# A change to a kernel

A Trainium2 kernel in raw Bass. Each change is traced through the code before it is run; then its result is given, and at the end why.

## The inputs

From the reference program:

~~~python
kernel_name = 'mk_adaln_d2_jaxref_r8_752cd1'
~~~

The reference program's inputs, by name, type and shape:

~~~text
L0_attn_x: float32 [4, 256, 256]
L0_attn_Wq: float32 [256, 2048]
L0_attn_Wk: float32 [256, 2048]
L0_attn_Wv: float32 [256, 2048]
L0_attn_Wz: float32 [256, 2048]
L0_attn_Wa: float32 [256, 16]
L0_attn_Wb: float32 [256, 16]
L0_attn_conv_q_w: float32 [2048, 4]
L0_attn_conv_k_w: float32 [2048, 4]
L0_attn_conv_v_w: float32 [2048, 4]
L0_attn_norm_w: float32 [2048]
L0_attn_Wout: float32 [2048, 256]
L0_ffn_lut: float32 [16]
L0_ffn_gate_idx: int32 [688, 256]
L0_ffn_up_idx: int32 [688, 256]
L0_ffn_down_idx: int32 [256, 688]
L0_c: float32 [4, 256]
L0_wmod: float32 [256, 1536]
L1_attn_wq_codes: float32 [256, 2048]
L1_attn_wq_scales: float32 [8, 2048]
L1_attn_bq: float32 [2048]
L1_attn_wk_codes: float32 [256, 2048]
L1_attn_wk_scales: float32 [8, 2048]
L1_attn_bk: float32 [2048]
L1_attn_wv_codes: float32 [256, 2048]
L1_attn_wv_scales: float32 [8, 2048]
L1_attn_bv: float32 [2048]
L1_attn_wo_codes: float32 [2048, 256]
L1_attn_wo_scales: float32 [64, 256]
L1_attn_bo: float32 [256]
L1_ffn_norm_w: float32 [256]
L1_ffn_gate_w: float32 [32, 256]
L1_ffn_w13: float32 [32, 256, 256]
L1_ffn_w2: float32 [32, 128, 256]
L1_ffn_shared_gate_w: float32 [256, 128]
L1_ffn_shared_up_w: float32 [256, 128]
L1_ffn_shared_down_w: float32 [128, 256]
L1_c: float32 [4, 256]
L1_wmod: float32 [256, 1536]
~~~

## The kernel

This version passes the check below. Parts that the changes do not touch are left out, as marked.

~~~python
from contextlib import ExitStack
import concourse.bass as bass
from concourse import mybir
ALU = mybir.AluOpType
ACT = mybir.ActivationFunctionType
AX = mybir.AxisListType
F32 = mybir.dt.float32
I32 = mybir.dt.int32
U32 = mybir.dt.uint32
P = 128
B, S, D = 4, 256, 256
T = B * S
KC = D // P
NT = T // P
H, HD, TAPS = 16, 128, 4
PAD = TAPS - 1
BAND = T + B * PAD
INTER, LUT = 688, 16
MT = -(-INTER // P)
# ... lines 20 to 25 stand in the diff
EW = 3 * D
# ... lines 27 to 33 stand in the diff
    ctx = ExitStack()
    named = {}
    def sg(name):
        if name not in named:
            named[name] = ctx.enter_context(nc.semaphore(name))
# ... lines 39 to 45 stand in the diff
        return ctx.enter_context(nc.sbuf_tensor(name, [P, cols], dt))[:, :]
    with ctx:
        psum = ctx.enter_context(nc.psum_tensor("psum", [P, 8 * 512], F32))[:, :]
        def bank(i, n=512):
            return psum[:, i * 512:i * 512 + n]
        x_t, h_t, G = sb("x_t", KC * T), sb("h_t", KC * T), sb("G", H * T)
        cst, par_in = sb("cst", C_ALL), sb("par_in", M_ALL)
        lut_w = sb("lut_w", LUTC)
        ident, ones, inv_d = cst[:, C_ID:C_ID + P], cst[:, C_ONE:C_ONE + P], cst[:, C_INV:C_INV + P]
# ... lines 55 to 66 stand in the diff
        stat, rstd, neg_half = few(NT), few(NT), few(2 * NT)
        ct = [few(KC * B), few(KC * B)]
# ... lines 69 to 78 stand in the diff
            for n in sizes:
                v.append(arena[:, o:o + n])
                o += n
# ... lines 82 to 97 stand in the diff
            T, T, T, T, T, T, 512, 512, 4 * 512, QKV, QKV, QKV, QKV, QKV, QKV, H * D, H * D)
        q_sb, k_sb, v_sb, prob, code, scl, w1 = [q0, q1], [k0, k1], [v0, v1], [p0, p1], [code0, code1], [scl0, scl1], [w10, w11]
        (xr, we0, we1, cb0, cb1, sg0, sg1, aa0, aa1, ov, code_t, oh, lg, ex, mk, eqs, pos, tot, m8, mi, mif) = carve(
# ... lines 101 to 107 stand in the diff
            return v.rearrange("p (b s) -> p b s", b=B)
        def by_tile(v, n=P):
            return v.rearrange("p (i t) -> p i t", t=n)
        def over_cols(v, n):
            return v.unsqueeze(2).broadcast_to([P, v.shape[1], n])
        def over_tiles(v, n):
            return v.unsqueeze(1).broadcast_to([P, n, v.shape[1]])
# ... lines 115 to 117 left out
        SA, CA, GA, SB_, CB, GB = range(6)
        block = ctx.enter_context(nc.Block())
        def mean_pe(pe, tag):
            for n in range(2):
                for k in range(KC):
# ... lines 123 to 135 stand in the diff
                i = nc.tensor.matmul(bank(4 + n), ones, ln_b[:, n * 512:n * 512 + 512], start=True, stop=True)
            i.then_inc(norm(tag, "spread")[0], 1)
        def square_act(act, tag, src, ready):
            act.wait_ge(*norm(*ready))
            nc.scalar.activation(ln_sq, src, ACT.Square).then_inc(norm(tag, "sq")[0], 1)
        def centre_dve(dve, tag):
            dve.wait_ge(*norm(tag, "mean"))
            for k in range(KC):
# ... lines 144 to 151 stand in the diff
                .then_inc(norm(tag, "diag")[0], 1)
        def rstd_pool(pool, tag):
            pool.wait_ge(*norm(tag, "stat"))
            nc.gpsimd.tensor_tensor(rstd, stat, neg_half[:, 0:NT], ALU.pow).then_inc(norm(tag, "rstd")[0], 1)
        def modulate_dve(dve, tag, l, w_shift, w_scale):
            dve.wait_ge(*norm(tag, "spread"))
            for k in range(KC):
                i = nc.vector.tensor_tensor(chunk(ln_c, k), chunk(ln_c, k), psum[:, 4 * 512:4 * 512 + T], ALU.mult)
            i.then_inc(norm(tag, "scaled")[0], 1)
            dve.wait_ge(*norm(tag, "scaled"))
            for k in range(KC):
                for b in range(B):
                    c = slice(k * T + b * S, k * T + b * S + S)
                    i = nc.vector.tensor_scalar(h_t[:, c], ln_c[:, c], modv(l, w_scale, k, b), modv(l, w_shift, k, b),
                                                ALU.mult, ALU.add)
            i.then_inc(norm(tag, "out")[0], 1)
        def layer_norm_dve(dve, tag, l, w_shift, w_scale):
            centre_dve(dve, tag)
            stat_dve(dve, tag, 1e-5)
            diag_dve(dve, tag)
            modulate_dve(dve, tag, l, w_shift, w_scale)
        def layer_norm_pe(pe, tag):
            mean_pe(pe, tag)
            var_pe(pe, tag)
            spread_pe(pe, tag)
# ... lines 177 to 185 left out
        def slot(i):
            return psum[:, i * T:i * T + T]
# ... lines 188 to 206 left out
        def since(h, n):
            return not isinstance(h, int) or h >= n
        def evens(h):
            return min(h + 1, H) if isinstance(h, int) else h + 1
        @block.sync
# ... lines 212 to 251 stand in the diff
                turn(2 * i, i, 0, True)
# ... lines 253 to 261 stand in the diff
                sp.dma_start(code[par], a["qkv_codes"][h]).then_inc(sg(f"a1_w{par}"), 16)
# ... lines 263 to 271 left out
            with sp.Fori(0, H // 2 - 1) as i:
                for par in range(2):
                    sp.wait_ge(sg("a1_wmul"), 2 * i + par + 1)
# ... lines 275 to 290 stand in the diff
            load_e(NE - 1, 0)
            for k in range(KC):
                sp.wait_ge(sg("y_out"), k + 1)
                sp.dma_start(out[:, k * T:(k + 1) * T], chunk(x_t, k)).then_inc(sg("out_written"), 16)
# ... lines 295 to 302 stand in the diff
                        i = nc.tensor.matmul(bank(6 + l)[:, f * B:f * B + B],
                                             wmod[l][:, k * 6 * D + f * P:k * 6 * D + f * P + P],
                                             ct[l][:, k * B:k * B + B], start=(k == 0), stop=(k == KC - 1))
# ... lines 306 to 312 stand in the diff
                for k in range(KC):
# ... lines 314 to 329 left out
            def turn(h, hh, par, st):
                def w(j, k):
                    return wh[par][:, (j * KC + k) * P:(j * KC + k) * P + P]
                if 1 in st:
                    pe.wait_ge(sg(f"a0_w{par}"), 16 * (hh + 1))
                    if since(h, 1):
                        pe.wait_ge(sg("a0_silu_v"), h)
# ... lines 337 to 342 stand in the diff
                    for i in range(NT):
                        t = nc.tensor.transpose(s_block(i), sz[par][:, i * P:i * P + P], ident)
                    t.then_inc(sg("a0_gT"), 1)
                if 1 in st:
# ... lines 347 to 359 stand in the diff
                    for i in range(NT):
# ... lines 361 to 378 left out
                if 1 in st:
                    for j, s in enumerate("qk"):
                        pe.wait_ge(sg("a0_sq_" + s), h + 1)
# ... lines 382 to 389 stand in the diff
                    pe.wait_ge(sg("a0_v_tok"), h)
                    pe.wait_ge(sg("a0_silu_z"), evens(h))
# ... lines 392 to 399 left out
                    m.then_inc(sg("a0_o"), 1)
# ... lines 401 to 407 stand in the diff
                        for h in range(H):
# ... lines 409 to 412 left out
            spread_pe(pe, "r0")
# ... lines 414 to 420 stand in the diff
                for o in range(KC):
# ... lines 422 to 425 left out
            for m in range(MT):
# ... lines 427 to 429 left out
                project(slot(0), lambda k: lut_w[:, k * INTER + m * P:k * INTER + m * P + r], r).then_inc(sg("f_g"), 1)
# ... lines 431 to 523 left out
            nc.tensor.matmul(bank(2)[:, 0:NT * E], ones, mk, start=True, stop=True).then_inc(sg("moe_count"), 1)
            pe.wait_ge(sg("moe_oh"), 1)
            for t in range(NT):
                i = nc.tensor.matmul(bank(3)[0:1, 0:E], tok_id[:, t:t + 1], oh[:, t * E:t * E + E], start=(t == 0), stop=(t == NT - 1))
# ... lines 528 to 540 stand in the diff
                    for n in range(2):
                        for k in range(KC):
# ... lines 543 to 549 stand in the diff
                        i = nc.tensor.matmul(bank(4 + 2 * m + n), we[par][:, 2 * D + m * P:2 * D + m * P + P],
                                             aa[par][:, n * 512:n * 512 + 512], start=first, stop=last, skip_group_check=True)
# ... lines 552 to 566 stand in the diff
            for l in range(2):
                nc.scalar.activation(ct[l], ct[l], ACT.Silu).then_inc(sg("silu_c"), 1)
# ... lines 569 to 571 left out
            nc.scalar.activation(b_sb, psum[0:H, 2 * 512:2 * 512 + T], ACT.Copy).then_inc(sg("b_sb"), 1)
            def turn(h, hh, par, st):
                def cw(w, j):
                    return par_in[:, bass.ds(M_CW + (w * H + h) * TAPS + j, 1)]
                def silu_and_tap(w, s, dst):
# ... lines 577 to 584 left out
                            act.wait_ge(sg("a0_vT"), h - 1)
# ... lines 586 to 591 stand in the diff
                    if not since(h, 1):
# ... lines 593 to 595 left out
                if 3 in st:
                    act.wait_ge(sg("a0_gT"), h - 1)
                    nc.scalar.activation(G[:, bass.ds((h - 2) * T, T)], psum[:, 4 * 512:4 * 512 + T], ACT.Copy,
                                         scale=par_in[:, bass.ds(M_NW + h - 2, 1)]).then_inc(sg("a0_gT_sb"), 1)
                if 1 in st:
                    silu_and_tap(1, "k", ck)
                    silu_and_tap(2, "v", cv[par])
                    for s in "qk":
# ... lines 604 to 606 left out
                        nc.scalar.activation(sqr[s], c_[s], ACT.Square).then_inc(sg("a0_sq_" + s), 1)
# ... lines 608 to 610 left out
                    nc.scalar.activation(sz[par], slot(1), ACT.Silu).then_inc(sg("a0_silu_z"), 1)
                    act.wait_ge(sg("a0_ab"), h + 1)
                    nc.scalar.activation(gate, gate, ACT.Tanh, scale=0.5).then_inc(sg("a0_tanh"), 1)
                if 2 in st:
# ... lines 615 to 625 stand in the diff
            square_act(act, "n1", ln_c, ("n1", "centred"))
            for m in range(MT):
# ... lines 628 to 631 left out
                nc.scalar.activation(gsb[0:r, :], slot(0)[0:r, :], ACT.Silu).then_inc(sg("f_silu"), 1)
            square_act(act, "n2", ln_c, ("n2", "centred"))
            def turn1(h, hh, par, st):
                old = 1 - par
                def expo(b):
# ... lines 637 to 642 left out
                    for i in range(2):
                        e = nc.scalar.activation(prob[b % 2][:, i * S:i * S + S], bank(4 + b % 2)[:, i * S:i * S + S], ACT.Exp,
                                                 bias=nmax[:, 2 * b + i:2 * b + i + 1], scale=SCALE,
                                                 accum_out=rsum[:, 2 * b + i:2 * b + i + 1])
# ... lines 647 to 678 left out
            def expert(e, par):
# ... lines 680 to 682 left out
                nc.scalar.activation(sgl[par], slot(0), ACT.Silu).then_inc(sg("moe_silu"), 1)
# ... lines 684 to 687 left out
                expert(2 * i + 1, 1)
# ... lines 689 to 695 stand in the diff
                nc.vector.tensor_copy(mod[l], bank(6 + l)[:, 0:6 * n]).then_inc(done, 1)
# ... lines 697 to 713 left out
                i.then_inc(done, 1)
# ... lines 715 to 726 stand in the diff
                    for j in range(1, TAPS):
                        if j > 1:
                            dve.wait_ge(sg("a0_conv_" + s), 3 * h + j - 1)
                        nc.vector.scalar_tensor_tensor(by_batch(dst), by_batch(u[s])[:, :, j:j + S],
# ... lines 731 to 786 stand in the diff
                i = nc.vector.tensor_tensor(chunk(ln_c, k), slot(k), rb, ALU.mult)
# ... lines 788 to 927 left out
            dve.wait_ge(sg("moe_down"), NE)
            nc.vector.tensor_tensor(ln_c, psum[:, 4 * 512:8 * 512], h_t, ALU.add).then_inc(sg("y3"), 1)
            dve.wait_ge(sg("y3"), 1)
            residual_dve(dve, "y_out", 1, GB, ln_c)
# ... lines 932 to 943 stand in the diff
            def turn(h, hh, par, st):
                def blocks(t):
                    return by_tile(t[:, 0:T])
                def seams(t):
# ... lines 948 to 963 stand in the diff
                    pool.wait_ge(sg("a0_b"), 16 * (h + 1))
                    nc.gpsimd.tensor_tensor(seams(gate), by_batch(gate[:, 0:T])[:, :, P:P + PAD],
                                            over_cols(a_head.rearrange("p (b j) -> p b j", j=2)[:, :, 0], PAD),
                                            ALU.mult).then_inc(sg("a0_ab_seam"), 1)
                    pool.wait_ge(sg("a0_ab_seam"), h + 1)
                    nc.gpsimd.tensor_tensor(blocks(gate), blocks(gate), over_cols(a_head, P), ALU.mult).then_inc(sg("a0_ab"), 1)
                    for j, s in enumerate("qk"):
                        pool.wait_ge(sg("a0_conv_" + s), 3 * h + 3)
                        if since(h, 1):
# ... lines 973 to 1010 stand in the diff
            rstd_pool(pool, "n2")
            def weights(h, par, hh):
                pool.wait_ge(sg(f"a1_w{par}"), 80 * (hh + 1))
                if since(h, 2):
                    pool.wait_ge(sg("a1_v"), h - 1)
                nc.gpsimd.tensor_tensor(w1[par], code[par], scl[par], ALU.mult).then_inc(sg("a1_wmul"), 1)
# ... lines 1017 to 1028 left out
def kernel(**inputs):
# ... lines 1030 to 1033 left out
    def rows(w):
        return np.ascontiguousarray(w.reshape(-1, P, w.shape[1]).transpose(1, 0, 2)).reshape(P, -1)
    def heads(ws):
        return np.ascontiguousarray(np.stack([w.reshape(KC, P, H, HD) for w in ws]).transpose(3, 2, 0, 1, 4)).reshape(H, P, -1)
# ... lines 1038 to 1040 left out
    d_, s_ = np.arange(P), np.arange(S)
# ... lines 1042 to 1044 left out
    seam_lag = P + np.arange(PAD)[None, :] - d_[:, None]
    cst = np.concatenate([
# ... lines 1047 to 1053 stand in the diff
    down = np.zeros((MT * P, D), np.int32)
# ... lines 1055 to 1062 left out
    arrays = {
# ... lines 1064 to 1067 left out
        "par_in": np.concatenate(
            [x[f"L0_attn_conv_{j}_w"].reshape(H, P, TAPS).transpose(1, 0, 2).reshape(P, -1) for j in "qkv"]
            + [per_head(x["L0_attn_norm_w"]), rows(x["L0_attn_Wa"]), rows(x["L0_attn_Wb"])]
# ... lines 1071 to 1077 stand in the diff
        "qkv_scales": np.ascontiguousarray(qkv_scales.transpose(3, 2, 0, 1, 4)).reshape(H, 4, QKV),
# ... lines 1079 to 1092 left out
~~~

## The check

Each version is built for the chip and then run in the instruction-level simulator with its race detector on. The run must end, and the outputs must be finite and agree with the reference within bounds. A version can fail by a data race, a semaphore race, a deadlock, NaN or inf, wrong values, a read of memory that it has not written, or a refusal by the build. The simulator fills memory that was never written with NaN and refuses most reads of bytes that still belong to an earlier tile.

## Change 1, to the kernel above

~~~diff
--- before.py
+++ after.py
@@ -20,6 +20,8 @@
 UPC = KC * INTER
 LUTC = 2 * UPC + MT * D
 LW = LUTC // H
+LTURN = LUT // 2
+LPRE = 4 * LW
 E, TOPK, CAP = 32, 4, 256
 NE = E + 1
 QKV = 3 * KC * P
@@ -27,7 +29,8 @@
 SCALE = float(HD) ** -0.5
 assert LW * H == LUTC and HD == P
 C_ID, C_ONE, C_INV, C_STRICT, C_MASK, C_SEAM, C_COS, C_SIN, C_IOTA, C_TOK = 0, 128, 256, 384, 512, 640, 643, 899, 1155, 1187
-C_ALL = 1195
+C_SEL = 1195
+C_ALL = C_SEL + 4 * NT - 1
 M_CW, M_NW, M_WA, M_WB, M_BQKV, M_BO, M_RMS, M_GW = 0, 192, 208, 240, 272, 320, 322, 324
 M_ALL = 324 + KC * E
 def build(nc, a, out, b_rows, code_rows):
@@ -39,7 +42,7 @@
         return named[name]
     def norm(tag, step):
         order = [t for t in ("n0", "r0", "n1", "n2", "n3", "n4")
-                 if t not in {"mean": "r0 n4", "centred": "r0 n4", "scaled": "r0 n4", "out": "r0 n4", "sq": "r0", "var": "r0"}
+                 if t not in {"mean": "r0 n4", "centred": "r0 n4", "scaled": "r0 n4", "out": "r0 n4", "sq": "r0", "var": "r0", "rows": "r0", "rows_sb": "r0"}
                  .get(step, "").split()]
         return sg("norm_" + step), order.index(tag) + 1
     def sb(name, cols, dt=F32):
@@ -55,12 +58,12 @@
         strict, mask, seam = cst[:, C_STRICT:C_STRICT + P], cst[:, C_MASK:C_MASK + P], cst[:, C_SEAM:C_SEAM + PAD]
         cos_t, sin_t = cst[:, C_COS:C_COS + S], cst[:, C_SIN:C_SIN + S]
         iota_e, tok_id = cst[:, C_IOTA:C_IOTA + E], cst[:, C_TOK:C_TOK + NT]
-        small = sb("small", 560)
+        small = sb("small", 680)
         used = [0]
         def few(n):
             v = small[:, used[0]:used[0] + n]
             used[0] += n
-            assert used[0] <= 560
+            assert used[0] <= 640
             return v
         mod = [few(6 * KC * B), few(6 * KC * B)]
         msgn, mabs = few(6 * KC * B), few(6 * KC * B)
@@ -69,10 +72,11 @@
         a_tok, a_head = few(H * NT), few(NT)
         ssq_s, rqk0, rqk1 = few(2 * NT), few(2 * NT), few(2 * NT)
         rqk = [rqk0, rqk1]
+        ss_all = few(H * NT)
         nmax, rsum, rinv = few(8), few(8), few(8)
         lut = few(LUT)
         a_star = few(2)
-        ARENA = 26256
+        ARENA = 25472
         arena = sb("arena", ARENA)
         def carve(*sizes, base=0):
             o, v = base, []
@@ -82,16 +86,19 @@
             assert o <= ARENA, o
             return v
         UW = B * (S + PAD)
-        (uq, uk, uv, cq, ck, cv0, cv1, swq, swk, qr, kr, sqq, sqk, sz0, sz1, gate, gm, A, v_tok, on, sqon, ssacc,
-         wh0, wh1, lidx, lt0, lt1, lacc) = carve(
-            UW, UW, UW, T, T, T, T, T, T, T, T, T, T, T, T, BAND, BAND, BAND, T, T, T, T,
-            4 * KC * P, 4 * KC * P, LW, LW, LW, LW)
+        (uq, uk, uv, cq, ck, cv0, cv1, swq, swk, qr, kr, sqq, sqk, sz0, sz1, gate, gm, A, v_tok, junk,
+         wh0, wh1, lidx, lt_all, lacc, rows_sb) = carve(
+            UW, UW, UW, T, T, T, T, T, T, T, T, T, T, T, T, BAND, BAND, BAND, T, T,
+            4 * KC * P, 4 * KC * P, LW, LTURN * LW, LW, P)
         u, c_ = {"q": uq, "k": uk, "v": uv}, {"q": cq, "k": ck}
         sw, rot, sqr = {"q": swq, "k": swk}, {"q": qr, "k": kr}, {"q": sqq, "k": sqk}
-        cv, sz, wh, lt = [cv0, cv1], [sz0, sz1], [wh0, wh1], [lt0, lt1]
+        cv, sz, wh = [cv0, cv1], [sz0, sz1], [wh0, wh1]
+        lt = [lt_all[:, j * LW:j * LW + LW] for j in range(LTURN)]
         lidx_i = lidx.bitcast(I32)
         wmod = [G[:, 0:KC * 6 * D], G[:, KC * 6 * D:2 * KC * 6 * D]]
         b_sb = G[0:H, 2 * KC * 6 * D:2 * KC * 6 * D + T]
+        (pre_idx, pre_tmp) = carve(LPRE, LUT * LPRE, base=5 * T)
+        (post_idx, post_tmp) = carve(LPRE, LPRE, base=9 * T + H * D)
         ln_c, ln_sq, ln_b, wout, rb, gsb, hsb0, hsb1 = carve(KC * T, KC * T, T, H * D, T, T, T, T)
         hsb = [hsb0, hsb1]
         (q0, q1, k0, k1, v0, v1, p0, p1, pt_all, code0, code1, scl0, scl1, w10, w11, wo_c, wo_s) = carve(
@@ -101,7 +108,7 @@
             KC * T, EW, EW, T, T, T, T, T, T, T, T, NT * E, NT * E, NT * E, NT * E, NT * E, NT * E, NT * E,
             NT * 8, NT * 8, NT * 8, base=5 * T)
         we, code_b, sgl, aa = [we0, we1], [cb0, cb1], [sg0, sg1], [aa0, aa1]
-        t_star = small[0:1, 520:520 + NE].bitcast(I32)
+        t_star = small[0:1, 640:640 + NE].bitcast(I32)
         def chunk(t, k):
             return t[:, k * T:(k + 1) * T]
         def by_batch(v):
@@ -123,13 +130,18 @@
                     i = nc.tensor.matmul(bank(n), inv_d, x_t[:, k * T + n * 512:k * T + n * 512 + 512],
                                          start=(k == 0), stop=(k == KC - 1))
             i.then_inc(norm(tag, "mean")[0], 1)
+        def select(i):
+            return cst[:, C_SEL + 2 * NT - 1 - i:C_SEL + 4 * NT - 1 - i]
         def var_pe(pe, tag):
             pe.wait_ge(*norm(tag, "sq"))
             for t in range(NT):
                 for k in range(KC):
-                    i = nc.tensor.matmul(bank(2)[:, t:t + 1], ln_sq[:, k * T + t * P:k * T + t * P + P], inv_d[:, 0:1],
-                                         start=(k == 0), stop=(k == KC - 1))
-            i.then_inc(norm(tag, "var")[0], 1)
+                    i = nc.tensor.matmul(bank(2)[0:2 * NT, 0:P], select(t), ln_sq[:, k * T + t * P:k * T + t * P + P],
+                                         start=(t == 0 and k == 0), stop=(t == NT - 1 and k == KC - 1))
+            i.then_inc(norm(tag, "rows")[0], 1)
+            pe.wait_ge(*norm(tag, "rows_sb"))
+            nc.tensor.transpose(bank(3)[:, 0:2 * NT], ln_b[0:2 * NT, 0:P], ident[0:2 * NT, 0:2 * NT])\
+                .then_inc(norm(tag, "var")[0], 1)
         def spread_pe(pe, tag):
             pe.wait_ge(*norm(tag, "diag"))
             for n in range(2):
@@ -144,8 +156,10 @@
                 i = nc.vector.tensor_tensor(chunk(ln_c, k), chunk(x_t, k), psum[:, 0:T], ALU.subtract)
             i.then_inc(norm(tag, "centred")[0], 1)
         def stat_dve(dve, tag, eps):
+            dve.wait_ge(*norm(tag, "rows"))
+            nc.vector.tensor_copy(ln_b[0:2 * NT, 0:P], bank(2)[0:2 * NT, 0:P]).then_inc(norm(tag, "rows_sb")[0], 1)
             dve.wait_ge(*norm(tag, "var"))
-            nc.vector.tensor_scalar(stat, bank(2)[:, 0:NT], eps, None, ALU.add).then_inc(norm(tag, "stat")[0], 1)
+            nc.vector.tensor_scalar(stat, bank(3)[:, 0:NT], 1.0 / D, eps, ALU.mult, ALU.add).then_inc(norm(tag, "stat")[0], 1)
         def diag_dve(dve, tag):
             dve.wait_ge(*norm(tag, "rstd"))
             nc.vector.tensor_tensor(by_tile(ln_b), over_tiles(ident, NT), over_cols(rstd, P), ALU.mult)\
@@ -212,40 +226,42 @@
         def _(sp):
             sp.dma_start(ct[0], a["c0"]).then_inc(sg("in_c"), 16)
             sp.dma_start(ct[1], a["c1"]).then_inc(sg("in_c"), 16)
+            sp.dma_start(x_t, a["x"]).then_inc(sg("in_x"), 16)
             sp.dma_start(cst, a["cst"]).then_inc(sg("in_cst"), 16)
-            sp.dma_start(x_t, a["x"]).then_inc(sg("in_x"), 16)
             sp.dma_start(wmod[0], a["wmod0"]).then_inc(sg("in_wmod0"), 16)
             sp.dma_start(wmod[1], a["wmod1"]).then_inc(sg("in_wmod1"), 16)
             sp.dma_start(par_in, a["par_in"]).then_inc(sg("in_par"), 16)
             sp.dma_start(lut, a["lut"].broadcast_to([P, LUT])).then_inc(sg("in_lut"), 16)
+            sp.dma_start(pre_idx.bitcast(I32), a["idx_pre"]).then_inc(sg("idx_pre"), 16)
+            sp.wait_ge(*norm("n0", "out"))
+            sp.wait_ge(sg("lut_pre"), LUT - 1)
             sp.dma_start(lidx_i, a["idx"][0]).then_inc(sg("a0_idx"), 16)
-            sp.wait_ge(*norm("n0", "out"))
             for par in range(2):
                 sp.dma_start(wh[par], a["w_qkvz"][par]).then_inc(sg(f"a0_w{par}"), 16)
             sp.wait_ge(sg("b_sb"), 1)
             sp.dma_start(b_rows, b_sb).then_inc(sg("b_rows"), 16)
             sp.wait_ge(sg("b_rows"), 16)
-            def lut_out(h):
-                sp.wait_ge(sg("a0_lut_add"), LUT * (h + 1))
-                sp.dma_start(lut_w[:, bass.ds(h * LW, LW)], lacc).then_inc(sg("a0_lut_out"), 16)
+            def lut_out(h, hh):
+                sp.wait_ge(sg("a0_lut_add"), LTURN * (h + 1))
+                sp.dma_start(lut_w[:, bass.ds(LPRE + hh * LW, LW)], lacc).then_inc(sg("a0_lut_out"), 16)
             def turn(h, hh, par, ahead):
                 if since(h, 1):
-                    for s in "qk":
-                        sp.wait_ge(sg("a0_rope_" + s), 2 * h)
-                    sp.wait_ge(sg("a0_gm"), 4 * (h - 1) + 2)
+                    sp.wait_ge(sg("a0_gm"), h)
                 sp.dma_start(gate[:, 0:T], b_rows[bass.ds(h, 1), :].broadcast_to([P, T])).then_inc(sg("a0_b"), 16)
-                if since(h, 1):
-                    lut_out(h - 1)
                 for s in "qk":
+                    if since(h, 1):
+                        sp.wait_ge(sg("a0_rope_" + s), h)
                     sp.wait_ge(sg("a0_conv_" + s), 3 * h + 3)
                     sp.dma_start(sw[s][0:64, :], c_[s][64:128, :]).then_inc(sg("a0_sw_" + s), 16)
                     sp.dma_start(sw[s][64:128, :], c_[s][0:64, :]).then_inc(sg("a0_sw_" + s), 16)
                 if ahead:
                     sp.wait_ge(sg("a0_z"), h + 1)
                     sp.dma_start(wh[par], a["w_qkvz"][h + 2]).then_inc(sg(f"a0_w{par}"), 16)
-                if ahead or par == 0:
-                    sp.wait_ge(sg("a0_lut_tmp"), LUT * (h + 1))
-                    sp.dma_start(lidx_i, a["idx"][h + 1]).then_inc(sg("a0_idx"), 16)
+                if par == 1:
+                    lut_out(h, hh)
+                    if ahead:
+                        sp.wait_ge(sg("a0_lut_tmp"), LTURN * (h + 1))
+                        sp.dma_start(lidx_i, a["idx"][hh + 1]).then_inc(sg("a0_idx"), 16)
             turn(0, 0, 0, True)
             turn(1, 0, 1, True)
             with sp.Fori(1, H // 2 - 1) as i:
@@ -253,9 +269,8 @@
                 turn(2 * i + 1, i, 1, True)
             turn(H - 2, H // 2 - 1, 0, False)
             turn(H - 1, H // 2 - 1, 1, False)
-            lut_out(H - 1)
             sp.wait_ge(sg("a0_gT_sb"), H)
-            sp.wait_ge(sg("a0_on"), H)
+            sp.dma_start(post_idx.bitcast(I32), a["idx_post"]).then_inc(sg("idx_post"), 16)
             sp.dma_start(wout, a["w_out"]).then_inc(sg("in_wout"), 16)
             sp.wait_ge(*norm("n2", "out"))
             def load1(h, par):
@@ -275,16 +290,23 @@
                     load1(2 * i + par + 2, par)
             sp.wait_ge(sg("moe_codeT"), 1)
             sp.dma_start(code_rows, code_t[0:NE, :]).then_inc(sg("code_rows"), 16)
+            def load_up(e, par):
+                sp.dma_start(we[par][:, 0:2 * D], a["w_moe"][e][:, 0:2 * D]).then_inc(sg(f"moe_w13_{par}"), 16)
+            def load_down(e, par):
+                sp.dma_start(we[par][:, 2 * D:EW], a["w_moe"][e][:, 2 * D:EW]).then_inc(sg(f"moe_w2_{par}"), 16)
             for e in range(2):
-                sp.dma_start(we[e], a["w_moe"][e]).then_inc(sg(f"moe_w{e}"), 16)
+                load_up(e, e)
+                load_down(e, e)
             sp.wait_ge(sg("code_rows"), 16)
             for e in range(2):
                 sp.dma_start(code_b[e], code_rows[e:e + 1, :].broadcast_to([P, T])).then_inc(sg(f"moe_c{e}"), 16)
             def load_e(e, par):
+                sp.wait_ge(sg("moe_u"), e - 1)
+                load_up(e, par)
                 sp.wait_ge(sg("moe_act"), 2 * (e - 1))
                 sp.dma_start(code_b[par], code_rows[bass.ds(e, 1), :].broadcast_to([P, T])).then_inc(sg(f"moe_c{par}"), 16)
                 sp.wait_ge(sg("moe_down"), e - 1)
-                sp.dma_start(we[par], a["w_moe"][e]).then_inc(sg(f"moe_w{par}"), 16)
+                load_down(e, par)
             with sp.Fori(1, NE // 2) as i:
                 load_e(2 * i, 0)
                 load_e(2 * i + 1, 1)
@@ -295,8 +317,8 @@
             sp.wait_ge(sg("out_written"), 16 * KC)
         @block.tensor
         def _(pe):
-            pe.wait_ge(sg("silu_c"), 2)
-            for l in range(2):
+            def modulation(l):
+                pe.wait_ge(sg("silu_c"), 2)
                 pe.wait_ge(sg(f"in_wmod{l}"), 16)
                 for f in range(6 * KC):
                     for k in range(KC):
@@ -306,7 +328,11 @@
                 i.then_inc(sg("mod_ps"), 1)
             pe.wait_ge(sg("in_x"), 16)
             pe.wait_ge(sg("in_cst"), 16)
-            layer_norm_pe(pe, "n0")
+            mean_pe(pe, "n0")
+            modulation(0)
+            var_pe(pe, "n0")
+            modulation(1)
+            spread_pe(pe, "n0")
             pe.wait_ge(*norm("n0", "out"))
             pe.wait_ge(sg("in_par"), 16)
             for t in range(NT):
@@ -337,6 +363,12 @@
                     if since(h, 2):
                         pe.wait_ge(sg("a0_v_tok"), h - 1)
                     project(slot(0), lambda k: w(0, k), P).then_inc(sg("a0_q"), 1)
+                if 2 in st:
+                    pe.wait_ge(sg("a0_rows_sb"), h)
+                    if since(h, 2):
+                        pe.wait_ge(sg("a0_ssq_s"), h - 1)
+                    nc.tensor.transpose(bank(7)[:, P:2 * P], rows_sb, ident)\
+                        .then_inc(sg("a0_ssqT"), 1)
                 if 3 in st:
                     pe.wait_ge(sg("a0_g"), h - 1)
                     pe.wait_ge(sg("a0_A"), h - 1)
@@ -347,13 +379,14 @@
                     if since(h, 1):
                         pe.wait_ge(sg("a0_silu_z"), h)
                     if since(h, 2):
-                        pe.wait_ge(sg("a0_on"), h - 1)
+                        pe.wait_ge(sg("a0_g"), h - 1)
+                        pe.wait_ge(sg("a0_sqo"), h - 1)
                     project(slot(1), lambda k: w(1, k), P).then_inc(sg("a0_k"), 1)
                     pe.wait_ge(sg("a0_silu_q"), h + 1)
                     project(slot(0), lambda k: w(2, k), P).then_inc(sg("a0_v"), 1)
                 if 2 in st:
-                    pe.wait_ge(sg("a0_rope_q"), 2 * h)
-                    pe.wait_ge(sg("a0_rope_k"), 2 * h)
+                    pe.wait_ge(sg("a0_rope_q"), h)
+                    pe.wait_ge(sg("a0_rope_k"), h)
                     if since(h, 2):
                         pe.wait_ge(sg("a0_gT_sb"), h - 1)
                         pe.wait_ge(sg("a0_A"), h - 1)
@@ -382,8 +415,9 @@
                         if since(h, 1) and j == 0:
                             pe.wait_ge(sg("a0_ssq_s"), h)
                         for i in range(NT):
-                            m = nc.tensor.matmul(bank(7)[:, j * NT + i:j * NT + i + 1], sqr[s][:, i * P:i * P + P],
-                                                 ones[:, 0:1], start=True, stop=True)
+                            n = j * NT + i
+                            m = nc.tensor.matmul(bank(7)[0:2 * NT, 0:P], select(n), sqr[s][:, i * P:i * P + P],
+                                                 start=(n == 0), stop=(n == 2 * NT - 1))
                     m.then_inc(sg("a0_ssq"), 1)
                 if 2 in st:
                     pe.wait_ge(sg("a0_A"), h)
@@ -401,7 +435,7 @@
             turns0(pe, turn)
             pe.wait_ge(sg("in_wout"), 16)
             pe.wait_ge(sg("a0_gT_sb"), H)
-            pe.wait_ge(sg("a0_on"), H)
+            pe.wait_ge(sg("a0_sqo"), H)
             def out_project(w):
                 for m in range(KC):
                     for n in range(2):
@@ -414,7 +448,9 @@
             pe.wait_ge(sg("x1"), 1)
             layer_norm_pe(pe, "n1")
             pe.wait_ge(*norm("n1", "out"))
-            pe.wait_ge(sg("a0_lut_out"), 16 * H)
+            pe.wait_ge(sg("lut_pre"), LUT - 1)
+            pe.wait_ge(sg("a0_lut_out"), 16 * (H // 2))
+            pe.wait_ge(sg("lut_post"), 2 * LUT - 1)
             def down(m):
                 r = min(P, INTER - m * P)
                 pe.wait_ge(sg("f_h"), m + 1)
@@ -528,13 +564,13 @@
             i.then_inc(sg("moe_star_ps"), 1)
             pe.wait_ge(sg("moe_code"), 1)
             for t in range(NT):
-                i = nc.tensor.transpose(bank(4)[0:E, 0:P] if False else psum[0:E, 4 * 512 + t * P:4 * 512 + t * P + P],
+                i = nc.tensor.transpose(psum[0:E, 4 * 512 + t * P:4 * 512 + t * P + P],
                                         ex[:, t * E:t * E + E], ident)
             i.then_inc(sg("moe_codeT_ps"), 1)
             pe.wait_ge(sg("moe_codeT"), 1)
             pe.wait_ge(sg("moe_star"), 1)
             def up_e(e, par, hh):
-                pe.wait_ge(sg(f"moe_w{par}"), 16 * (hh + 1))
+                pe.wait_ge(sg(f"moe_w13_{par}"), 16 * (hh + 1))
                 for j, (ready, done) in enumerate((("moe_silu", "moe_g"), ("moe_gu", "moe_u"))):
                     if since(e, 1):
                         pe.wait_ge(sg(ready), e)
@@ -543,7 +579,8 @@
                             i = nc.tensor.matmul(slot(j)[:, n * 512:n * 512 + 512], we[par][:, k * D + j * P:k * D + j * P + P],
                                                  xr[:, k * T + n * 512:k * T + n * 512 + 512], start=(k == 0), stop=(k == KC - 1))
                     i.then_inc(sg(done), 1)
-            def down_e(e, par, first=False, last=False):
+            def down_e(e, par, hh, first=False, last=False):
+                pe.wait_ge(sg(f"moe_w2_{par}"), 16 * (hh + 1))
                 pe.wait_ge(sg("moe_act"), 2 * (e + 1))
                 for m in range(KC):
                     for n in range(2):
@@ -552,15 +589,15 @@
                 i.then_inc(sg("moe_down"), 1)
             up_e(0, 0, 0)
             up_e(1, 1, 0)
-            down_e(0, 0, first=True)
+            down_e(0, 0, 0, first=True)
             with pe.Fori(1, NE // 2) as i:
                 up_e(2 * i, 0, i)
-                down_e(2 * i - 1, 1)
+                down_e(2 * i - 1, 1, i - 1)
                 up_e(2 * i + 1, 1, i)
-                down_e(2 * i, 0)
+                down_e(2 * i, 0, i)
             up_e(NE - 1, 0, NE // 2)
-            down_e(NE - 2, 1)
-            down_e(NE - 1, 0, last=True)
+            down_e(NE - 2, 1, NE // 2 - 1)
+            down_e(NE - 1, 0, NE // 2, last=True)
         @block.scalar
         def _(act):
             act.wait_ge(sg("in_c"), 32)
@@ -586,6 +623,7 @@
                     elif since(h, 1):
                         act.wait_ge(sg("a0_sw_" + s), 32 * h)
                         act.wait_ge(sg("a0_rc_" + s), h)
+                        act.wait_ge(sg("a0_sq_" + s), h)
                     nc.scalar.activation(by_batch(dst), by_batch(u[s])[:, :, 0:S], ACT.Copy, scale=cw(w, 0))\
                         .then_inc(sg("a0_tap_" + s), 1)
                 if 1 in st:
@@ -615,11 +653,22 @@
                     act.wait_ge(sg("a0_vT"), h)
                     if since(h, 2):
                         act.wait_ge(sg("a0_o"), h - 1)
-                    nc.scalar.activation(v_tok, slot(0), ACT.Copy).then_inc(sg("a0_v_tok"), 1)
-                    act.wait_ge(sg("a0_on"), h)
-                    if since(h, 2):
-                        act.wait_ge(sg("a0_ss"), h - 1)
-                    nc.scalar.activation(sqon, on, ACT.Square).then_inc(sg("a0_sqon"), 1)
+                    act.wait_ge(sg("a0_rqk"), h)
+                    for i in range(NT):
+                        c = slice(i * P, i * P + P)
+                        m = nc.scalar.activation(v_tok[:, c], slot(0)[:, c], ACT.Copy,
+                                                 scale=rqk[1 - par][:, NT + i:NT + i + 1])
+                    m.then_inc(sg("a0_v_tok"), 1)
+                    act.wait_ge(sg("a0_o"), h)
+                    if since(h, 2):
+                        act.wait_ge(sg("a0_sqo"), h - 1)
+                    for i in range(NT):
+                        if i == NT // 2:
+                            m.then_inc(sg("a0_sqo_lo"), 1)
+                            act.wait_ge(sg("a0_g_hi"), h)
+                        m = nc.scalar.activation(junk[:, i * P:i * P + P], slot(1)[:, i * P:i * P + P], ACT.Square, scale=rqk[1 - par][:, i:i + 1],
+                                                 accum_out=ss_all[:, bass.ds((h - 1) * NT + i, 1)])
+                    m.then_inc(sg("a0_sqo"), 1)
             turns0(act, turn)
             act.wait_ge(*norm("r0", "spread"))
             nc.scalar.activation(rb, psum[:, 4 * 512:4 * 512 + T], ACT.Copy).then_inc(sg("rms_sb"), 1)
@@ -689,7 +738,7 @@
             expert(NE - 1, 0)
         @block.vector
         def _(dve):
-            for l in range(2):
+            def modulation(l):
                 dve.wait_ge(sg("mod_ps"), l + 1)
                 n = KC * B
                 done = sg(f"mod{l}")
@@ -715,12 +764,21 @@
                 dve.wait_ge(done, 4)
             dve.wait_ge(sg("in_x"), 16)
             dve.wait_ge(sg("in_cst"), 16)
-            layer_norm_dve(dve, "n0", 0, SA, CA)
+            centre_dve(dve, "n0")
+            modulation(0)
+            stat_dve(dve, "n0", 1e-5)
+            diag_dve(dve, "n0")
+            dve.wait_ge(sg("in_lut"), 16)
+            dve.wait_ge(sg("idx_pre"), 16)
+            for j in range(LUT):
+                nc.vector.tensor_scalar(pre_tmp[:, j * LPRE:j * LPRE + LPRE], pre_idx.bitcast(I32), float(j), lut[:, j:j + 1],
+                                        ALU.is_equal, ALU.mult).then_inc(sg("pre_tmp"), 1)
+            modulate_dve(dve, "n0", 0, SA, CA)
+            modulation(1)
             dve.wait_ge(sg("ab_ps"), 1)
             nc.vector.tensor_copy(a_tok.rearrange("p (h i) -> p h i", i=NT),
                                   bank(0)[:, 0:NT * H].rearrange("p (i h) -> p h i", h=H)).then_inc(sg("a_sb"), 1)
             dve.wait_ge(sg("in_par"), 16)
-            dve.wait_ge(sg("in_lut"), 16)
             def turn(h, hh, par, st):
                 def conv(w, s, dst):
                     dve.wait_ge(sg("a0_tap_" + s), h + 1)
@@ -731,56 +789,80 @@
                                                        par_in[:, bass.ds(M_CW + (w * H + h) * TAPS + j, 1)],
                                                        by_batch(dst), ALU.mult, ALU.add).then_inc(sg("a0_conv_" + s), 1)
                 def rope(s):
-                    dve.wait_ge(sg("a0_sw_" + s), 32 * (h + 1))
-                    nc.vector.tensor_tensor(by_batch(sw[s]), by_batch(sw[s]), over_tiles(sin_t, B), ALU.mult)\
-                        .then_inc(sg("a0_rope_" + s), 1)
-                    dve.wait_ge(sg("a0_rope_" + s), 2 * h + 1)
-                    dve.wait_ge(sg("a0_rc_" + s), h + 1)
+                    dve.wait_ge(sg("a0_rs_" + s), h + 1)
                     nc.vector.tensor_tensor(rot[s], rot[s], sw[s], ALU.add).then_inc(sg("a0_rope_" + s), 1)
                 def look(js):
                     for j in js:
-                        if j == 0:
-                            dve.wait_ge(sg("a0_idx"), 16 * (h + 1))
-                        if since(h, 1) or j >= 2:
-                            dve.wait_ge(sg("a0_lut_add"), LUT * h + j - 1)
-                        nc.vector.tensor_scalar(lt[j % 2], lidx_i, float(j), lut[:, j:j + 1], ALU.is_equal, ALU.mult)\
+                        if j == 0 and par == 0:
+                            dve.wait_ge(sg("a0_idx"), 16 * (hh + 1))
+                        if j == 0 and since(h, 1):
+                            dve.wait_ge(sg("a0_lut_add"), LTURN * h)
+                        n = par * LTURN + j
+                        nc.vector.tensor_scalar(lt[j], lidx_i, float(n), lut[:, n:n + 1], ALU.is_equal, ALU.mult)\
                             .then_inc(sg("a0_lut_tmp"), 1)
+                def seams(t):
+                    return t[:, T:BAND].rearrange("p (b j) -> p b j", j=PAD)
+                if 2 in st:
+                    dve.wait_ge(sg("a0_tanh"), h)
+                    nc.vector.scalar_tensor_tensor(by_tile(gm[:, 0:T]), by_tile(gate[:, 0:T]), 1.0, over_tiles(mask, NT),
+                                                   ALU.add, ALU.mult)
+                    nc.vector.scalar_tensor_tensor(seams(gm), seams(gate), 1.0, over_tiles(seam, B), ALU.add, ALU.mult)\
+                        .then_inc(sg("a0_gm"), 1)
                 if 1 in st:
                     conv(0, "q", cq)
-                    look(range(0, 4))
+                    look(range(0, LTURN // 2))
+                if 2 in st:
+                    dve.wait_ge(sg("a0_ssqT"), h)
+                    if since(h, 2):
+                        dve.wait_ge(sg("a0_rqk"), h - 1)
+                    nc.vector.tensor_scalar(ssq_s, bank(7)[:, P:P + 2 * NT], 1e-24, None, ALU.max).then_inc(sg("a0_ssq_s"), 1)
+                if 1 in st:
                     conv(1, "k", ck)
                 if 2 in st:
                     dve.wait_ge(sg("a0_S"), h)
-                    dve.wait_ge(sg("a0_gm"), 4 * h)
+                    dve.wait_ge(sg("a0_gm"), h)
                     if since(h, 2):
                         dve.wait_ge(sg("a0_o"), h - 1)
                     nc.vector.tensor_tensor(A, psum[:, 4 * 512:4 * 512 + BAND], gm, ALU.mult).then_inc(sg("a0_A"), 1)
                 if 1 in st:
-                    look(range(4, 8))
                     conv(2, "v", cv[par])
                     rope("q")
-                    look(range(8, 12))
+                    look(range(LTURN // 2, LTURN))
                     rope("k")
                     dve.wait_ge(sg("a0_ssq"), h + 1)
                     if since(h, 1):
-                        dve.wait_ge(sg("a0_rqk"), h)
-                    nc.vector.tensor_scalar(ssq_s, bank(7)[:, 0:2 * NT], 1e-24, None, ALU.max).then_inc(sg("a0_ssq_s"), 1)
+                        dve.wait_ge(sg("a0_ssqT"), h)
+                    nc.vector.tensor_copy(rows_sb[0:2 * NT, :], bank(7)[0:2 * NT, 0:P]).then_inc(sg("a0_rows_sb"), 1)
                 if 2 in st:
                     dve.wait_ge(sg("a0_o"), h)
-                    dve.wait_ge(sg("a0_rqk"), h)
-                    if since(h, 2):
-                        dve.wait_ge(sg("a0_sqon"), h - 1)
-                        dve.wait_ge(sg("a0_g"), h - 1)
-                    nc.vector.tensor_tensor(by_tile(on), by_tile(slot(1)), over_cols(rqk[1 - par][:, 0:NT], P), ALU.mult)\
-                        .then_inc(sg("a0_on"), 1)
-                if 1 in st:
-                    look(range(12, 16))
+                    dve.wait_ge(sg("a0_silu_z"), h)
+                    for n in range(NT):
+                        i = (n + NT // 2) % NT
+                        if n == NT // 2:
+                            m.then_inc(sg("a0_g_hi"), 1)
+                            dve.wait_ge(sg("a0_sqo_lo"), h)
+                        c = slice(i * P, i * P + P)
+                        m = nc.vector.scalar_tensor_tensor(sz[1 - par][:, c], slot(1)[:, c], rqk[1 - par][:, i:i + 1],
+                                                           sz[1 - par][:, c], ALU.mult, ALU.mult)
+                    m.then_inc(sg("a0_g"), 1)
             turns0(dve, turn)
-            dve.wait_ge(sg("a0_ss"), H)
-            nc.vector.tensor_reduce(stat, by_tile(ssacc), AX.X, ALU.add).then_inc(sg("rms_sum"), 1)
+            dve.wait_ge(sg("a0_sqo"), H)
+            nc.vector.tensor_reduce(stat, ss_all.rearrange("p (h i) -> p i h", i=NT), AX.X, ALU.add).then_inc(sg("rms_sum"), 1)
             dve.wait_ge(sg("rms_sum"), 1)
             nc.vector.tensor_scalar(stat, stat, 1.0 / (H * HD), 1e-6, ALU.mult, ALU.add).then_inc(norm("r0", "stat")[0], 1)
             diag_dve(dve, "r0")
+            dve.wait_ge(sg("idx_post"), 16)
+            tail, n = lut_w[:, LUTC - LPRE:LUTC], 0
+            for j in range(LUT):
+                if n:
+                    dve.wait_ge(sg("lut_post"), n)
+                nc.vector.tensor_scalar(post_tmp if j else tail, post_idx.bitcast(I32), float(j), lut[:, j:j + 1],
+                                        ALU.is_equal, ALU.mult).then_inc(sg("lut_post"), 1)
+                n += 1
+                if j:
+                    dve.wait_ge(sg("lut_post"), n)
+                    nc.vector.tensor_tensor(tail, tail, post_tmp, ALU.add).then_inc(sg("lut_post"), 1)
+                    n += 1
             dve.wait_ge(sg("a0_out"), 1)
             dve.wait_ge(sg("rms_sb"), 1)
             for k in range(KC):
@@ -932,12 +1014,19 @@
         @block.gpsimd
         def _(pool):
             nc.gpsimd.memset(neg_half, -0.5).then_inc(sg("half"), 1)
-            nc.gpsimd.memset(small[0:1, 520:520 + NE].bitcast(I32), 0).then_inc(sg("star_zero"), 1)
+            nc.gpsimd.memset(small[0:1, 640:640 + NE].bitcast(I32), 0).then_inc(sg("star_zero"), 1)
             pool.wait_ge(sg("half"), 1)
             rstd_pool(pool, "n0")
+            for j in range(1, LUT):
+                pool.wait_ge(sg("pre_tmp"), j + 1)
+                if j > 1:
+                    pool.wait_ge(sg("lut_pre"), j - 1)
+                nc.gpsimd.tensor_tensor(lut_w[:, 0:LPRE], pre_tmp[:, 0:LPRE] if j == 1 else lut_w[:, 0:LPRE],
+                                        pre_tmp[:, j * LPRE:j * LPRE + LPRE], ALU.add).then_inc(sg("lut_pre"), 1)
             pool.wait_ge(*norm("n0", "out"))
             for s in "qkv":
-                i = nc.gpsimd.memset(by_batch(u[s])[:, :, 0:PAD], 0.0)
+                nc.gpsimd.memset(by_batch(u[s])[:, :, 0:PAD], 0.0)
+            i = nc.gpsimd.memset(rows_sb, 0.0)
             i.then_inc(sg("pads"), 1)
             pool.wait_ge(sg("a_sb"), 1)
             pool.wait_ge(sg("in_cst"), 16)
@@ -948,16 +1037,22 @@
                     return t[:, T:BAND].rearrange("p (b j) -> p b j", j=PAD)
                 def add(js):
                     for j in js:
-                        if j == 0:
+                        if j == 0 and par == 0:
                             continue
-                        pool.wait_ge(sg("a0_lut_tmp"), LUT * h + j + 1)
-                        if j == 1:
+                        pool.wait_ge(sg("a0_lut_tmp"), LTURN * h + j + 1)
+                        if j == 1 and par == 0:
                             if since(h, 1):
-                                pool.wait_ge(sg("a0_lut_out"), 16 * h)
+                                pool.wait_ge(sg("a0_lut_out"), 16 * hh)
                             nc.gpsimd.tensor_tensor(lacc, lt[0], lt[1], ALU.add).then_inc(sg("a0_lut_add"), 2)
                         else:
-                            pool.wait_ge(sg("a0_lut_add"), LUT * h + j)
-                            nc.gpsimd.tensor_tensor(lacc, lacc, lt[j % 2], ALU.add).then_inc(sg("a0_lut_add"), 1)
+                            pool.wait_ge(sg("a0_lut_add"), LTURN * h + j)
+                            nc.gpsimd.tensor_tensor(lacc, lacc, lt[j], ALU.add).then_inc(sg("a0_lut_add"), 1)
+                if 2 in st:
+                    pool.wait_ge(sg("a0_ssq_s"), h)
+                    if since(h, 2):
+                        pool.wait_ge(sg("a0_g"), h - 1)
+                        pool.wait_ge(sg("a0_sqo"), h - 1)
+                    nc.gpsimd.tensor_tensor(rqk[1 - par], ssq_s, neg_half, ALU.pow).then_inc(sg("a0_rqk"), 1)
                 if 1 in st:
                     nc.gpsimd.tensor_copy(a_head, a_tok[:, bass.ds(h * NT, NT)]).then_inc(sg("a0_a"), 1)
                     pool.wait_ge(sg("a0_a"), h + 1)
@@ -973,38 +1068,10 @@
                             pool.wait_ge(sg("a0_S"), h)
                         nc.gpsimd.tensor_tensor(by_batch(rot[s]), by_batch(c_[s]), over_tiles(cos_t, B), ALU.mult)\
                             .then_inc(sg("a0_rc_" + s), 1)
-                        add(range(4 * j, 4 * j + 4))
-                    pool.wait_ge(sg("a0_tanh"), h + 1)
-                    if since(h, 1):
-                        pool.wait_ge(sg("a0_A"), h)
-                    nc.gpsimd.tensor_tensor(blocks(gm), blocks(gate), over_tiles(mask, NT), ALU.mult).then_inc(sg("a0_gm"), 1)
-                    nc.gpsimd.tensor_tensor(seams(gm), seams(gate), over_tiles(seam, B), ALU.mult).then_inc(sg("a0_gm"), 1)
-                    pool.wait_ge(sg("a0_gm"), 4 * h + 2)
-                    nc.gpsimd.tensor_tensor(blocks(gm), blocks(gm), over_tiles(mask, NT), ALU.add)
-                    nc.gpsimd.tensor_tensor(seams(gm), seams(gm), over_tiles(seam, B), ALU.add).then_inc(sg("a0_gm_add"), 1)
-                    add(range(8, 12))
-                    pool.wait_ge(sg("a0_ssq_s"), h + 1)
-                    if since(h, 2):
-                        pool.wait_ge(sg("a0_on"), h - 1)
-                    nc.gpsimd.tensor_tensor(rqk[par], ssq_s, neg_half, ALU.pow).then_inc(sg("a0_rqk"), 1)
-                    pool.wait_ge(sg("a0_rqk"), h + 1)
-                    pool.wait_ge(sg("a0_gm_add"), h + 1)
-                    rk = rqk[par][:, NT:2 * NT]
-                    nc.gpsimd.tensor_tensor(blocks(gm), blocks(gm), over_cols(rk, P), ALU.mult).then_inc(sg("a0_gm"), 1)
-                    nc.gpsimd.tensor_tensor(seams(gm), seams(gm), over_cols(rk.rearrange("p (b j) -> p b j", j=2)[:, :, 0], PAD),
-                                            ALU.mult).then_inc(sg("a0_gm"), 1)
-                if 2 in st:
-                    pool.wait_ge(sg("a0_on"), h)
-                    pool.wait_ge(sg("a0_silu_z"), h)
-                    nc.gpsimd.tensor_tensor(sz[1 - par], sz[1 - par], on, ALU.mult).then_inc(sg("a0_g"), 1)
-                    pool.wait_ge(sg("a0_sqon"), h)
-                    if not since(h, 2):
-                        nc.gpsimd.tensor_copy(ssacc, sqon).then_inc(sg("a0_ss"), 1)
-                    else:
-                        pool.wait_ge(sg("a0_ss"), h - 1)
-                        nc.gpsimd.tensor_tensor(ssacc, ssacc, sqon, ALU.add).then_inc(sg("a0_ss"), 1)
-                if 1 in st:
-                    add(range(12, 16))
+                        pool.wait_ge(sg("a0_sw_" + s), 32 * (h + 1))
+                        nc.gpsimd.tensor_tensor(by_batch(sw[s]), by_batch(sw[s]), over_tiles(sin_t, B), ALU.mult)\
+                            .then_inc(sg("a0_rs_" + s), 1)
+                        add(range(j * LTURN // 2, (j + 1) * LTURN // 2))
             turns0(pool, turn)
             rstd_pool(pool, "r0")
             rstd_pool(pool, "n1")
@@ -1047,7 +1114,8 @@
         np.eye(P), np.ones((P, P)), np.full((P, P), 1.0 / D), lag > 0,
         ((lag >= 0) & (lag < TAPS)) * (0.5 * SCALE), (seam_lag < TAPS) * (0.5 * SCALE),
         np.cos(np.concatenate([ang, ang])), np.concatenate([-np.sin(ang), np.sin(ang)]),
-        np.tile(np.arange(E), (P, 1)), d_[:, None] + P * np.arange(NT)[None, :]], axis=1).astype(f)
+        np.tile(np.arange(E), (P, 1)), d_[:, None] + P * np.arange(NT)[None, :],
+        np.tile(np.arange(4 * NT - 1) == 2 * NT - 1, (P, 1))], axis=1).astype(f)
     idx = np.zeros((P, LUTC), np.int32)
     idx[:, 0:UPC] = rows(x["L0_ffn_gate_idx"].T)
     idx[:, UPC:2 * UPC] = rows(x["L0_ffn_up_idx"].T)
@@ -1071,7 +1139,8 @@
             + [per_head(x[f"L1_attn_b{j}"]) for j in "qkv"]
             + [x["L1_attn_bo"].reshape(KC, P).T, x["L1_ffn_norm_w"].reshape(KC, P).T, rows(x["L1_ffn_gate_w"].T)], axis=1),
         "lut": x["L0_ffn_lut"].reshape(1, LUT),
-        "idx": np.ascontiguousarray(idx.reshape(P, H, LW).transpose(1, 0, 2)),
+        "idx_pre": idx[:, 0:LPRE], "idx_post": idx[:, LUTC - LPRE:],
+        "idx": idx[:, LPRE:LUTC - LPRE].reshape(P, H // 2, LW).transpose(1, 0, 2),
         "w_qkvz": heads([x[f"L0_attn_W{j}"] for j in "qkvz"]),
         "w_out": rows(x["L0_attn_Wout"]),
         "qkv_codes": heads([x[f"L1_attn_w{j}_codes"] for j in "qkv"]),
~~~

### Trace

1. Hunks in order.
- Constants: `LTURN`=8, `LPRE`=1072, `C_SEL`=1195, `C_ALL`=1226; `norm` drops r0 from `rows` and `rows_sb`.
- `small` grows to 680, `t_star` moves to 640, `ss_all` is new; `ARENA` becomes 25472.
- Carves: `lt_all`, `rows_sb`, `junk`, pre and post buffers.
- `select`, `var_pe`, `stat_dve`: rows in bank 2, transpose into bank 3.
- SP: index loads, `lut_out` per pair of heads, new `a0_gm`/`a0_rope_` counts, split expert loads `moe_w13_`/`moe_w2_`.
- PE: modulation split, `a0_ssqT`, bank 7 rows, waits on `a0_sqo`.
- ACT: scaled `v_tok`, Square with `accum_out`, `a0_sqo_lo`.
- DVE: pre and post lookups, `gm`, `ssq_s`, `a0_g`, `a0_g_hi`.
- Pool: pre adds, `rqk` moved to stage 2, `a0_rs_`; old `gm`, `ssacc` and `g` work removed.
- Host: selector columns, index split.

2. Space. The first carve is 3·1036 + 12·1024 + 3·1036 + 2·1024 + 2·1024 + 268 + 2144 + 268 + 128 = 25408, under 25472. The pre carve ends at 5120+1072+17152 = 23344, the post carve at 13312+1072+1072 = 15456. The printed SBUF tensors come to 2048+2048+16384+1226+388+4288+680+25472 = 52534 words, 210136 bytes, against about 212992 usable. `t_star` ends at 673 of 680, and `few` is held to 640.

3. Selector. `select(i)` takes columns 15-i to 30-i of a strip with its one at 15, so column c is one exactly at c=i. For t=0 and t=7, row t of bank 2 gets the sum over partitions, and the other rows add zero. One `start` at t=0, k=0 and one `stop` at the end make one group. Per the Trainium skill's PSUM page, `first_mm` clears bits over the bank and the written quadrants; no other matmul enters bank 2 during the group. The factor 1/D returns in `stat_dve` as `1.0 / D, eps, ALU.mult, ALU.add`. Values agree.

4. Could `ln_b` be overwritten too early? DVE writes 16 rows, PE transposes after `rows_sb`, and `diag_dve` rewrites after `rstd`, which follows `stat`, which follows `var`. Ordered.

5. n0 interleave: could it lock? PE runs mean, modulation(0), var, modulation(1), spread. DVE runs centre, modulation(0) on `mod_ps`≥1, then stat. `var_pe` needs `rows_sb` from DVE, which of the two modulations needs only modulation(0). DVE's later lookup needs `idx_pre`, issued by SP before its first wait. No cycle. DVE reads bank 7 in modulation(1) before its first conv, and PE's first ssq into bank 7 depends on that conv through the Square.

6. Pre table. DVE raises `pre_tmp` 1 to 16; Pool's j=1 waits 2, j=15 waits 16 and `lut_pre`≥14, ending at 15 = `LUT - 1`. Does the first head overwrite these buffers? SP's `lidx`, `wh` and `gate` loads sit behind `lut_pre`≥15. `lt[0]` at 22868 waits on `a0_idx`. `cv0` at 5156 is written by ACT; Pool raises `pads` after the adds, but ACT's wait for `pads` is in left-out lines. ACT's taps read those pad columns, so they need that wait in any case. Nothing printed breaks it.

7. Middle table. Even head: j=1 adds 2, j=2..7 add 6, total 8. Odd head: eight ones. At h=1 SP waits 16, at h=15 it waits 128. Destinations run 1072+hh·268, ending at 3216 = 4288-1072. `idx[hh+1]` peaks at 7 of 0..7. `lacc` restarts after `a0_lut_out`≥16·hh; PE wants 16·8. `lt` reuse waits `a0_lut_add`≥8h. Counts close.

8. Post table. 1 + 2·15 = 31 = `2 * LUT - 1`, every DVE step awaiting the previous one. Its buffers lie over `sqk`, `sz0`, `sz1` and the start of `gate`. The load follows `a0_gT_sb`≥16, which follows `a0_g`≥16 and PE's last reads. The dropped `a0_on` wait is covered by the same chain. `hsb1` ends at 13312, where post begins.

9. Gate. At turn h DVE waits `a0_tanh`≥h and forms (tanh+1)·mask, the old value. SP reloads `gate` after `a0_gm`≥h. ACT raises tanh at the end of its stage 1 in turn h-1, so turn 1 needs only turn 0. `A` waits `a0_gm`≥h. The old rk factor on key rows moves to `v_tok` through `scale=rqk[1 - par][:, NT + i:NT + i + 1]`; the seam used the even block's factor, which belongs to the same key rows.

10. Bank 7. Turn h: the transpose waits `a0_rows_sb`≥h and `a0_ssq_s`≥h-1; DVE reads columns 128..143 after `a0_ssqT`≥h; the next ssq group waits `a0_ssq_s`≥h; DVE copies rows after `a0_ssq`≥h+1 and `a0_ssqT`≥h. PE and DVE alternate. Rows 16..127 of `rows_sb` come from `memset(rows_sb, 0.0)`, which carries `pads`. No collision is visible, and no unwritten bytes follow from the printed lines.

11. Slot 1 has two readers, ACT and DVE, and the PSUM page says two reads of one bank × quadrant collide. ACT starts with i=0..3 (bank 2), raises `a0_sqo_lo`, then waits `a0_g_hi`≥h. DVE starts with i=4..7 (bank 3), raises `a0_g_hi`, then waits `a0_sqo_lo`≥h. Both first halves are independent, so neither collision nor lock. PE's next k projection waits both `a0_g` and `a0_sqo`≥h-1.

12. Does DVE read `rqk` unguarded? It waits `a0_o`≥h; PE's o waits `a0_v_tok`, raised after ACT's `a0_rqk`≥h. Ordered transitively. Pool rewrites `rqk[1 - par]` after `a0_g` and `a0_sqo`≥h-1, past head h-3's reads. `ssq_s` is rewritten after `a0_rqk`≥h-1.

13. Rope. Pool multiplies `cos` and then, after `a0_sw_`≥32(h+1), `sin`. DVE waits only `a0_rs_`; both Pool operations use the same partitions per core, and the GPSIMD page has each core finish its share of N before N+1. SP's next swap waits `a0_rope_`≥h and PE's S waits h, matching one increment per turn. Pool's `add` in turn h needs DVE looks issued before the matching rope wait. No cycle.

14. `ss_all` gets head h-1 at column (h-1)·8+i, for h=1 and h=16 columns 0..7 and 120..127; the reduction over h waits `a0_sqo`≥16. `accum_out` is an ACT operand already used for `rsum`; the ScalarE page says it gives the sum of the fp32 results along the free dimension.

15. Experts. `load_up(e)` waits `moe_u`≥e-1, which up_e(e-2) reaches. e=2: 1; e=32: 31. Down halves: e=31 uses hh=15, e=32 uses hh=16, matching 16 and 17 loads. Column halves 0:512 and 512:768 are disjoint.

16. Host and hidden lines. The index slices are no longer made contiguous in print; the array handling is left out, so nothing is charged. Left-out waits on removed counters cannot be checked.

17. Weighing: no printed fault. The riskiest new access is the pair of slot 1 reads, closed by `act.wait_ge(sg("a0_g_hi"), h)` and `dve.wait_ge(sg("a0_sqo_lo"), h)`. The remainder of doubt lies in the unseen lines around `pads`. The forecast is a pass.

Verdict before the run: it passes the check (chance of passing: 77 in 100).

### Result

The version passed the check.

## Why change 1 passed

A near version failed with a data race:

~~~text
PsumBankConflict: PSUM bank conflict (core 0): PE WRITE(psum) and the earlier DVE READ(psum) both use PSUM bank 7, partitions 0-31, and nothing orders them: the earlier instruction is DVE instruction #84 and engine PE is only synchronized with DVE instructions through #79.
[cut]
~~~

From that version to this one:

~~~diff
--- before.py
+++ after.py
@@ -77,5 +77,5 @@
         lut = few(LUT)
         a_star = few(2)
-        ARENA = 24576
+        ARENA = 25472
         arena = sb("arena", ARENA)
         def carve(*sizes, base=0):
@@ -89,5 +89,5 @@
         (uq, uk, uv, cq, ck, cv0, cv1, swq, swk, qr, kr, sqq, sqk, sz0, sz1, gate, gm, A, v_tok, junk,
          wh0, wh1, lidx, lt_all, lacc, rows_sb) = carve(
-            UW, UW, UW, T, T, T, T, T, T, T, T, T, T, T, T, BAND, BAND, BAND, T, P,
+            UW, UW, UW, T, T, T, T, T, T, T, T, T, T, T, T, BAND, BAND, BAND, T, T,
             4 * KC * P, 4 * KC * P, LW, LTURN * LW, LW, P)
         u, c_ = {"q": uq, "k": uk, "v": uv}, {"q": cq, "k": ck}
@@ -414,5 +414,5 @@
                         pe.wait_ge(sg("a0_sq_" + s), h + 1)
                         if since(h, 1) and j == 0:
-                            pe.wait_ge(sg("a0_rows_sb"), h)
+                            pe.wait_ge(sg("a0_ssq_s"), h)
                         for i in range(NT):
                             n = j * NT + i
@@ -661,6 +661,11 @@
                     m.then_inc(sg("a0_v_tok"), 1)
                     act.wait_ge(sg("a0_o"), h)
+                    if since(h, 2):
+                        act.wait_ge(sg("a0_sqo"), h - 1)
                     for i in range(NT):
-                        m = nc.scalar.activation(junk, slot(1)[:, i * P:i * P + P], ACT.Square, scale=rqk[1 - par][:, i:i + 1],
+                        if i == NT // 2:
+                            m.then_inc(sg("a0_sqo_lo"), 1)
+                            act.wait_ge(sg("a0_g_hi"), h)
+                        m = nc.scalar.activation(junk[:, i * P:i * P + P], slot(1)[:, i * P:i * P + P], ACT.Square, scale=rqk[1 - par][:, i:i + 1],
                                                  accum_out=ss_all[:, bass.ds((h - 1) * NT + i, 1)])
                     m.then_inc(sg("a0_sqo"), 1)
@@ -832,5 +837,9 @@
                     dve.wait_ge(sg("a0_o"), h)
                     dve.wait_ge(sg("a0_silu_z"), h)
-                    for i in range(NT):
+                    for n in range(NT):
+                        i = (n + NT // 2) % NT
+                        if n == NT // 2:
+                            m.then_inc(sg("a0_g_hi"), 1)
+                            dve.wait_ge(sg("a0_sqo_lo"), h)
                         c = slice(i * P, i * P + P)
                         m = nc.vector.scalar_tensor_tensor(sz[1 - par][:, c], slot(1)[:, c], rqk[1 - par][:, i:i + 1],
~~~

The near version broke at bank 7. PE writes ssq rows to `bank(7)[0:2 * NT, 0:P]` and the transpose to `bank(7)[:, P:2 * P]`; DVE reads both. The columns are disjoint, but the PSUM page says a PE write and a DVE access collide per bank × 32-partition quadrant, whatever the columns.

In turn h DVE reads `bank(7)[:, P:P + 2 * NT]` after its q convolution. PE's first ssq matmul of that turn needs `a0_sq_q`≥h+1, which follows that convolution and not the read. The added order comes from `pe.wait_ge(sg("a0_ssq_s"), h)`: the h-th increment is that read.

The near version waited `a0_rows_sb`≥h there. The transpose had already waited for that value, and it marks only the earlier row copy. The message fits: PE write, earlier DVE read, bank 7, partitions 0-31 (the 16 rows' quadrant), PE synchronized only through DVE #79 while the reader is #84. The message does not name the reader, but the count fits the `ssq_s` operation: after the last q convolution step come the four operations of `look(range(0, LTURN // 2))`, and the read is the fifth, as #84 is to #79.

On a chip. No chip run of this version is shown, and a pass in the simulator leaves that open.

The trace in hindsight. Step 10 decided it: its "the next ssq group waits `a0_ssq_s`≥h" is the line whose absence gave the near version's conflict, and the reads at columns 128..143 recount correctly. Step 17 named the slot 1 pair as riskiest, while the run shown stopped at bank 7; step 11's two-way handshake is sound by the code, with banks 2 and 3 correct. Steps 6 and 16 rested partly on left-out lines: ACT's wait for `pads`, the host's array handling and waits on removed counters. The pass settles these for the check only. No second fault was named.

To carry over. When two PE results share a PSUM bank and 32-partition quadrant and another engine reads them in turn, check that every PE write there is ordered after the latest read of either region, even at disjoint columns; a wait on an earlier read's counter is not enough.
